# A change to a kernel

A Trainium2 kernel in raw Bass. Each change is traced through the code before it is run; then its result is given, and at the end why.

## The inputs

From the reference program:

~~~python
kernel_name = 'mk_conv_preact_d4_conv_nchw512_r2_dc5b54'
~~~

The reference program's inputs, by name, type and shape:

~~~text
x: float32 [32, 256, 28, 28]
L0_conv_gate_w: float32 [8, 256]
L0_conv_gate_b: float32 [8]
L0_conv_expert_w: float32 [8, 256, 256]
L1_conv_dw_w: float32 [256, 1, 3, 3]
L1_conv_dw_b: float32 [256]
L1_conv_bn1_g: float32 [256]
L1_conv_bn1_b: float32 [256]
L1_conv_bn1_m: float32 [256]
L1_conv_bn1_v: float32 [256]
L1_conv_pw_w: float32 [256, 256, 1, 1]
L1_conv_pw_b: float32 [256]
L1_conv_bn2_g: float32 [256]
L1_conv_bn2_b: float32 [256]
L1_conv_bn2_m: float32 [256]
L1_conv_bn2_v: float32 [256]
L2_conv_Wqkv: float32 [256, 768]
L2_conv_bqkv: float32 [768]
L2_conv_Wln: float32 [256, 256]
L2_conv_bln: float32 [256]
~~~

## The kernel

This version passes the check below. Parts that the changes do not touch are left out, as marked.

~~~python
from contextlib import ExitStack
import concourse.bass as bass
from concourse import mybir
ALU = mybir.AluOpType
ACT = mybir.ActivationFunctionType
F32 = mybir.dt.float32
F32R = mybir.dt.float32r
BF16 = mybir.dt.bfloat16
AX = mybir.AxisListType
P = 128
IMAGES = 32
C = 256
J = C // P
H = W = 28
HW = H * W
HALF = HW // 2
EXPERTS = 8
# ... lines 18 to 20 left out
TOK = 112
M = HW // TOK
BOX_ROWS = 3
STRIPS = 4
SUB = P // STRIPS
PACKED = EXPERTS // STRIPS
GATE_STEPS = 15
XW = HW + 2
UNROLL = 2
STAGES = 7
# ... lines 31 to 38 left out
QUARTER = HW // STRIPS
GN_SQ, GN_VAR, GN_R, GN_DONE = 1, 2, 3, 4
class Image:
# ... lines 42 to 47 left out
    def times(self, per, more=0):
        if self.pair is None:
            return per * self.offset + more
        return self.pair * (per * UNROLL) + (per * self.offset + more)
    @property
    def odd(self):
# ... lines 54 to 61 left out
    def first(self):
# ... lines 63 to 66 left out
class Count:
    def __init__(self, sem, per=1):
        self.sem, self.per = sem, per
    def at(self, image, count=None):
        return image.times(self.per, self.per if count is None else count)
class DmaCount:
    def __init__(self, sems):
        self.sems = sems
    def of(self, image):
        return self.sems[image.odd]
    def at(self, image):
        turn = 16 * (image.offset // 2 + 1)
        return turn if image.pair is None else image.pair * 16 + turn
def build(nc, x, gate_wT, gate_b, expert_rows, mix_pattern, dw_w, channel_params, pw_wT, w_qk, b_qk, w_vT, w_ln, group_mean, ident, out):
    with ExitStack() as ctx:
        def sb(name, shape, dt=F32):
            return ctx.enter_context(nc.sbuf_tensor(name, shape, dt))
        def sem(name):
            return ctx.enter_context(nc.semaphore(name))
        def sig(name, per=1):
            return Count(sem(name), per)
# ... lines 88 to 104 left out
        bn_scale = sb("bn_scale", [P, 2, J])
        bn_shift = sb("bn_shift", [P, 2, J])
        bn_tmp = sb("bn_tmp", [P, 2, J])
        qk_mean = sb("qk_mean", [P, J, 2])
        bqk_mean = sb("bqk_mean", [1, 2])
# ... lines 110 to 117 stand in the diff
        h = sb("h", [P, 2, J, HW])
        pw_masked = sb("pw_masked", [P, J, C])
        x2 = sb("x2", [P, 2, J, HW])
        xn2 = sb("xn2", [P, J, HW])
        xn2_parts = sb("xn2_parts", [P, 2, J, HW], F32R)
        q2 = sb("q2", [P, J, HW])
# ... lines 124 to 126 left out
        q4 = fourth[:, 0:J * HW].rearrange("p (j n) -> p j n", j=J)
        junk = sb("junk", [P, M * C], BF16)
# ... lines 129 to 131 left out
        q_parts = sb("q_parts", [P, 2, J, HW], F32R)
        x3 = sb("x3", [P, J, HW])
# ... lines 134 to 136 left out
        wv_ln = x2[:, 1].rearrange("p j n -> p (j n)")[:, 0:2 * J * C].rearrange("p (w j n) -> p w j n", w=2, j=J)
# ... lines 138 to 141 left out
        gn_in = sb("gn_in", [P, 4, 4])
        gn_avg = sb("gn_avg", [P, 4, 4])
# ... lines 144 to 147 left out
        gn_r, gn_s = gn_rs[:, 0], gn_rs[:, 1]
# ... lines 149 to 151 left out
        z = sb("z", [P, EXPERTS])
        zz = sb("zz", [P, 2, EXPERTS, EXPERTS])
        excess = sb("excess", [P, EXPERTS])
        support = sb("support", [P, 2, EXPERTS])
        tau = sb("tau", [P, 4])
# ... lines 157 to 163 stand in the diff
        ymask = sb("ymask", [P, J])
        k_sum = sb("k_sum", [TOK, M])
        k_eps = sb("k_eps", [TOK, M])
        k_rec = sb("k_rec", [TOK, M])
        k_rec2 = sb("k_rec2", [TOK, M])
# ... lines 169 to 173 left out
        conv_ps = ctx.enter_context(nc.psum_tensor("conv_ps", [P, 4, 512], F32))
        tile_ps = ctx.enter_context(nc.psum_tensor("tile_ps", [P, 3, 512], F32))
        small_ps = ctx.enter_context(nc.psum_tensor("small_ps", [P, 512], F32))
        held = {name: sem(f"held_{name}") for name in ("dve", "pool", "sp")}
        def hold(eng, name):
            eng.sem_inc(held[name], 1)
# ... lines 180 to 183 left out
        setup_act = sem("setup_act")
        setup_pe = sem("setup_pe")
        setup_pool = sem("setup_pool")
        bias_moved = sem("bias_moved")
        x_loaded = DmaCount([sem("x_loaded_even"), sem("x_loaded_odd")])
# ... lines 189 to 195 stand in the diff
        mean_column = sig("mean_column")
# ... lines 197 to 203 stand in the diff
        dw_step = [sig(f"dw_step{j}", TAPS) for j in range(J)]
        h_ready = sig("h_ready", J)
        h_over_sum = sig("h_over_sum", J)
        hmask_step = sig("hmask_step")
        pw_masked_ready = sig("pw_masked_ready", J)
        pw_mm = sig("pw_mm", J)
        y_ready = sig("y_ready", J)
        y_over_sum = sig("y_over_sum", J)
# ... lines 212 to 251 left out
        x_dram = x.rearrange("b (j p) h w -> b p j (h w)", p=P)
        out_dram = out.rearrange("b (j p) h w -> b p j (h w)", p=P)
        def half(j):
            return slice(j * P, (j + 1) * P)
        def split(tile):
            return tile.rearrange("p (a n) -> p a n", a=2)
# ... lines 258 to 262 left out
        def x3_of(E):
            return x1[:, E.odd] if E.pair is None and E.offset == IMAGES - 1 else x3[:]
        def image_rows(tile):
            return tile.rearrange("p (h w) -> p h w", w=W)
        def conv_banks(j):
            return conv_ps[:, 2 * j:2 * j + 2, 0:HALF]
        def run(eng, step):
            first, last = 8, IMAGES - 2
            for t in range(-1, first):
                step(Image(None, t))
            with eng.Fori(first // UNROLL, last // UNROLL) as pair:
# ... lines 274 to 280 left out
        gate_loads = [
            (gmean[:], group_mean),
            (gate_w_sb[:], gate_wT.rearrange("(j p) k -> p j k", p=P)),
            (gate_b_sb[:], gate_b[None, :].to_broadcast([P, EXPERTS])),
# ... lines 285 to 292 left out
            (dw_sb[:], dw_w.rearrange("(j p) a b c -> p j (a b c)", p=P)),
            (idn[:], ident),
            (pw_sb[:], pw_wT.rearrange("(j p) o -> p j o", p=P)),
        ]
# ... lines 297 to 303 stand in the diff
                sp.dma_start(dst, src).then_inc(w_loaded, 16)
            for g in range(PACKED):
                for s in range(STRIPS):
                    sp.dma_start(expert_sb[:, g, s, :], expert_rows[:, g, s, :]).then_inc(experts_loaded, 16)
            def step(t):
                Z, E, F = t + 1, t - 4, t - 5
                if Z.active and (Z.pair is not None or Z.offset > 0):
# ... lines 311 to 317 stand in the diff
                    sp.dma_start(out_dram[E.times(1)], x3[:]).then_inc(stored.of(E), 16)
                if F.in_tail:
                    for j in range(J):
                        sp.wait_ge(tail_step.sem, tail_step.at(F - (IMAGES - TAIL), 5 * (j + 1)))
                        sp.dma_start(out_dram[F.offset][:, j, :], x3_of(F)[:, j, :]).then_inc(tail_stored, 16)
            run(sp, step)
            sp.wait_ge(tail_stored, 16 * J * TAIL)
            for last in (Image(None, IMAGES - TAIL - 2), Image(None, IMAGES - TAIL - 1)):
                sp.wait_ge(stored.of(last), stored.at(last))
                for rows in rows_added:
                    sp.wait_ge(rows.of(last), rows.at(last))
        @block.tensor
        def _(pe):
            def setup():
                pe.wait_ge(w_loaded, LOADED)
                for i in range(J):
                    for d in range(J):
                        mm = nc.tensor.matmul(tile_ps[:, 0, i * C:(i + 1) * C], wvT_sb[:, d, half(i)],
                                              wln_sb[:, d, :], start=(d == 0), stop=(d == J - 1))
                mm.then_inc(setup_pe, 1)
                for o in range(J):
                    for d in range(J):
                        mm = nc.tensor.matmul(tile_ps[:, 1, o:o + 1], wln_sb[:, d, half(o)], bv_col[:, d:d + 1],
# ... lines 341 to 344 left out
                for d in range(J):
                    mm = nc.tensor.matmul(tile_ps[:, 2, 0:C], bv_col[:, d:d + 1].to_broadcast([P, P]), wln_sb[:, d, :],
                                          start=(d == 0), stop=(d == J - 1))
                mm.then_inc(setup_pe, 1)
# ... lines 349 to 358 left out
            def group_means(Z, A, C_, E):
                if A.active:
                    pe.wait_ge(gate_step.sem, gate_step.at(A, 4))
                elif A.started:
# ... lines 363 to 368 stand in the diff
                        pe.wait_ge(gn_sums[layer].sem, gn_sums[layer].at(img))
                nc.tensor.matmul(small_ps[:, 0:16], gmean[:], gn_in[:].rearrange("p l n -> p (l n)"), start=True,
                                 stop=True).then_inc(gn_mm.sem, 1)
            def gate_logits(A):
                pe.wait_ge(gn_read.sem, gn_read.at(A))
                pe.wait_ge(gate_step.sem, gate_step.at(A, 3))
                for j in range(J):
                    mm = nc.tensor.matmul(small_ps[:, 0:EXPERTS], ones[:], gate_in[:, j, :], start=(j == 0),
                                          stop=(j == J - 1))
                mm.then_inc(gate_mm.sem, 1)
            def conv_tile(j, parts, first=True, last=True):
                for i, (wt, act) in enumerate(parts):
                    for a in range(2):
                        mm = nc.tensor.matmul(conv_ps[:, 2 * j + a, 0:HALF], wt[:, half(j)],
                                              act[:, a * HALF:(a + 1) * HALF],
                                              start=(first and i == 0), stop=(last and i == len(parts) - 1),
                                              skip_group_check=True)
                return mm
            def by_parts(wt, act):
                return [(wt[:, u, i, :], act[:, v, i, :]) for i in range(J) for u, v in ((0, 0), (0, 1), (1, 0))]
            def to_tokens(b, bank, source):
                for s, m in enumerate(PAIRS[b]):
                    for i in range(J):
                        mm = nc.tensor.transpose(tile_ps[0:TOK, bank, s * C + i * P:s * C + (i + 1) * P],
                                                 source[:, i, m * TOK:(m + 1) * TOK], idn[:])
                return mm
            def key_sums(D):
# ... lines 396 to 399 left out
                for n in range(2 * M):
                    m, strip = n % M, n % STRIPS
                    weight, keys, cols = (k_rec[:, m:m + 1], k2, slice(0, C)) if n < M else (k_rec2[:, m:m + 1], k4, slice(C, 2 * C))
                    mm = nc.tensor.matmul(tile_ps[strip * SUB:(strip + 1) * SUB, KSUM_BANK, cols],
                                          weight.to_broadcast([TOK, SUB]), keys[:, m, :], start=(m < STRIPS),
                                          stop=(m + STRIPS >= M), skip_group_check=True)
                mm.then_inc(ksum_mm.sem, 1)
            def key_norms(E):
                pe.wait_ge(ksum_read.sem, ksum_read.at(E))
                for c in range(J):
                    mm = nc.tensor.matmul(tile_ps[:, KSUM_BANK, c:c + 1], k_rows[:, 1, half(c)], ones[:, 0:1], start=True,
                                          stop=True, skip_group_check=True)
                mm.then_inc(knorm_mm.sem, 1)
            def attention_weights(E):
                pe.wait_ge(kx_lo.sem, kx_lo.at(E))
                pe.wait_ge(ksum_read.sem, ksum_read.at(E))
                for c in range(J):
                    dst = tile_ps[:, ATTN_BANK, c * C:(c + 1) * C]
                    nc.tensor.matmul(dst, k_rows[:, 0, half(c)], bv_ln[:], start=True, stop=False)
                    for i in range(J):
                        for u, v in ((0, 0), (0, 1), (1, 0)):
                            mm = nc.tensor.matmul(dst, kx_parts[:, u, i, half(c)], w_out[:, v, i, :], start=False,
                                                  stop=(i == J - 1 and u == 1))
                mm.then_inc(attn_w_mm.sem, 1)
            def value_out(B, D, E, F, j):
                wait_free((B, x1_ready, j + 1), (D, y_ready, j + 1), (E, q2_ready, j + 1))
                conv_tile(j, by_parts(w_out, xn2_parts), last=False).then_inc(value_mm.sem, 1)
            def attention_out(E, j):
                pe.wait_ge(attn_lo.sem, attn_lo.at(E))
                pe.wait_ge(q_lo.sem, q_lo.at(E))
                conv_tile(j, by_parts(attn_parts, q_parts), first=False).then_inc(attn_mm.sem, 1)
            def pointwise(C_, halves):
                pe.wait_ge(h_ready.sem, h_ready.at(C_))
                pe.wait_ge(pw_masked_ready.sem, pw_masked_ready.at(C_))
                for j in halves:
                    wait_free((C_ - 1, q2_ready, j + 1), (C_ + 1, x1_ready, j + 1))
                    conv_tile(j, [(pw_masked[:, i, :], h[:, C_.odd, i, :]) for i in range(J)]).then_inc(pw_mm.sem, 1)
            def keys(D):
                pe.wait_ge(xn2_lo.sem, xn2_lo.at(D))
                before = [[(D - 1, attn_lo, J)], [(D - 1, kx_lo, 1)], [(D - 1, knorm_read, 1)], [(D, k2_ready, 2)]]
                for b in range(4):
                    wait_free(*before[b])
                    for s, m in enumerate(PAIRS[b]):
                        dst = tile_ps[0:TOK, K_BANK[b], s * C:(s + 1) * C]
                        nc.tensor.matmul(dst, ones16[:], bqk16[:, C:2 * C], start=True, stop=False)
                        for i in range(J):
                            for u, v in ((0, 0), (0, 1), (1, 0)):
                                mm = nc.tensor.matmul(dst, xn2_parts[:, u, i, m * TOK:(m + 1) * TOK],
                                                      wqk[:, v, i, C:2 * C], start=False, stop=(i == J - 1 and u == 1))
                    mm.then_inc(k_mm.sem, 1)
# ... lines 450 to 453 left out
            def query_sums(D):
                pe.wait_ge(q4_ready.sem, q4_ready.at(D))
                pe.wait_ge(xT_ready.sem, xT_ready.at(D, 4))
                for j in range(J):
                    for s in range(STRIPS):
                        mm = nc.tensor.matmul(tile_ps[s * SUB:(s + 1) * SUB, Q4_BANK, 0:QUARTER], ones[:, 0:SUB],
                                              q4[:, j, s * QUARTER:(s + 1) * QUARTER], start=(j == 0), stop=(j == J - 1),
                                              skip_group_check=True)
                mm.then_inc(q4_sum.sem, 1)
            def query_scales(D):
                pe.wait_ge(alpha_step.sem, alpha_step.at(D))
                pe.wait_ge(xT_ready.sem, xT_ready.at(D, 6))
                for a in range(2):
                    for s in range(2):
                        row = (2 * a + s) * SUB
                        mm = nc.tensor.matmul(tile_ps[:, ALPHA_BANK[a], s * QUARTER:(s + 1) * QUARTER],
                                              idn[:, row:row + 1].to_broadcast([P, P]), q_alpha[:, 1, :], start=True,
                                              stop=True)
                    mm.then_inc(alpha_mm.sem, 1)
# ... lines 473 to 478 left out
            def mix_experts(A):
                pe.wait_ge(experts_loaded, EXPERTS_LOADED)
                pe.wait_ge(gate_step.sem, gate_step.at(A))
                for g in range(PACKED):
                    for s in range(STRIPS):
                        mm = nc.tensor.matmul(small_ps[s * SUB:(s + 1) * SUB, :], mix_w[:, g, :], expert_sb[:, g, s, :],
# ... lines 485 to 501 stand in the diff
                pe.wait_ge(xT_ready.sem, xT_ready.at(D))
                for i in range(J):
                    for m in range(M):
                        mm = nc.tensor.matmul(tile_ps[:, KX_BANK, i * C:(i + 1) * C], xT[:, m, half(i)], k2[:, m, :],
                                              start=(m == 0), stop=(m == M - 1))
                mm.then_inc(kx_mm.sem, 1)
            def step(t):
                Z, A, B, C_, D, E, F = (t + 1 - n for n in range(STAGES))
                if E.active:
                    value_out(B, D, E, F, 0)
                    key_norms(E)
                    attention_weights(E)
                    value_out(B, D, E, F, 1)
                if A.active:
                    gate_logits(A)
                if t.first:
# ... lines 518 to 534 left out
                if t.first:
# ... lines 536 to 540 left out
                if t.pair is not None or t.offset < IMAGES + STAGES - 3:
                    group_means(Z, A, C_, E)
            run(pe, step)
        @block.vector
        def _(dve):
# ... lines 546 to 550 left out
            def parts_of(dst, source):
                did(nc.vector.tensor_copy(dst[:, 0], source))
                did(nc.vector.tensor_tensor(dst[:, 1], source, dst[:, 0].bitcast(F32), ALU.subtract))
            dve.wait_ge(gate_loaded, GATE_LOADED)
            def setup_weights():
                dve.wait_ge(w_loaded, LOADED)
                for j in range(J):
                    for s in range(2):
                        cols = slice(s * C, (s + 1) * C)
                        did(nc.vector.tensor_reduce(qk_mean[:, j, s:s + 1], wqk_raw[:, j, cols], AX.X, ALU.add))
                        did(nc.vector.tensor_scalar(qk_mean[:, j, s:s + 1], qk_mean[:, j, s:s + 1], 1.0 / C, None, ALU.mult))
                        did(nc.vector.tensor_scalar(wqk_raw[:, j, cols], wqk_raw[:, j, cols], qk_mean[:, j, s:s + 1], None,
                                                    ALU.subtract))
                for s in range(2):
                    cols = slice(s * C, (s + 1) * C)
                    did(nc.vector.tensor_reduce(bqk_mean[:, s:s + 1], bqk_row[:, cols], AX.X, ALU.add))
                    did(nc.vector.tensor_scalar(bqk_mean[:, s:s + 1], bqk_mean[:, s:s + 1], 1.0 / C, None, ALU.mult))
                    did(nc.vector.tensor_scalar(bqk_row[:, cols], bqk_row[:, cols], bqk_mean[:, s:s + 1], None,
                                                ALU.subtract))
                did(nc.vector.tensor_copy(bqk_parts[:, 0, :], bqk_row))
                did(nc.vector.tensor_tensor(bqk_rest[:, 0, :], bqk_row, bqk_parts[:, 0, :], ALU.subtract))
# ... lines 572 to 590 left out
            def variances(A):
# ... lines 592 to 596 left out
                nc.vector.tensor_tensor(gn_sq[:], mean, mean, ALU.mult).then_inc(gn.sem, 1)
                dve.wait_ge(gn.sem, gn.at(A, GN_SQ))
                nc.vector.scalar_tensor_tensor(gn_var[:], mean_sq, GN_EPS, gn_sq[:], ALU.add,
                                               ALU.subtract).then_inc(gn.sem, 1)
            def scales_shifts(A):
                dve.wait_ge(gn_sqrt.sem, gn_sqrt.at(A))
                nc.vector.reciprocal(gn_r, gn_sd[:]).then_inc(gn.sem, 1)
                dve.wait_ge(gn.sem, gn.at(A, GN_R))
                nc.vector.scalar_tensor_tensor(gn_s, gn_avg[:, :, 0:2], -1.0, gn_r, ALU.mult,
                                               ALU.mult).then_inc(gn.sem, 1)
            def box_scale(A, F):
# ... lines 608 to 610 left out
                nc.vector.tensor_scalar(box_rs[:], gn_rs[:, :, 3, :], 1.0 / TAPS, None, ALU.mult).then_inc(box_scaled.sem, 1)
            def gate_logits(A):
                s = gate_step
                dve.wait_ge(gn.sem, gn.at(A))
                nc.vector.scalar_tensor_tensor(pooled[:, 0, :], gn_in[:, 0, 0:2], 1.0 / HW, gn_r[:, 0, :], ALU.mult,
                                               ALU.mult).then_inc(s.sem, 1)
                dve.wait_ge(s.sem, s.at(A, 1))
                nc.vector.tensor_tensor(pooled[:, 1, :], pooled[:, 0, :], gn_s[:, 0, :], ALU.add).then_inc(s.sem, 1)
                dve.wait_ge(s.sem, s.at(A, 2))
                nc.vector.tensor_tensor(gate_in[:], gate_w_sb[:],
                                        pooled[:, 1, :].unsqueeze(2).to_broadcast([P, J, EXPERTS]),
                                        ALU.mult).then_inc(s.sem, 1)
            def sparsemax(A):
                s = gate_step
                dve.wait_ge(gate_mm.sem, gate_mm.at(A))
                nc.vector.tensor_tensor(z[:], small_ps[:, 0:EXPERTS], gate_b_sb[:], ALU.add).then_inc(s.sem, 1)
                dve.wait_ge(s.sem, s.at(A, 4))
                nc.vector.tensor_tensor(zz[:, 0], z[:].unsqueeze(1).to_broadcast([P, EXPERTS, EXPERTS]),
                                        z[:].unsqueeze(2).to_broadcast([P, EXPERTS, EXPERTS]),
                                        ALU.subtract).then_inc(s.sem, 1)
# ... lines 631 to 633 left out
                nc.vector.tensor_reduce(excess[:], zz[:, 1], AX.X, ALU.add).then_inc(s.sem, 1)
                dve.wait_ge(s.sem, s.at(A, 7))
                nc.vector.tensor_scalar(support[:, 0, :], excess[:], 1.0, None, ALU.is_lt).then_inc(s.sem, 1)
                nc.vector.scalar_tensor_tensor(support[:, 1, :], excess[:], 1.0, z[:], ALU.is_lt,
                                               ALU.mult).then_inc(s.sem, 1)
                dve.wait_ge(s.sem, s.at(A, 9))
                nc.vector.tensor_reduce(tau[:, 0:2], support[:], AX.X, ALU.add).then_inc(s.sem, 1)
# ... lines 641 to 643 left out
                nc.vector.scalar_tensor_tensor(tau[:, 3:4], tau[:, 1:2], 1.0, tau[:, 2:3], ALU.subtract,
                                               ALU.mult).then_inc(s.sem, 1)
                dve.wait_ge(s.sem, s.at(A, 12))
                nc.vector.scalar_tensor_tensor(gate[:], z[:], tau[:, 3:4], mix_const[:, 0:EXPERTS], ALU.subtract,
                                               ALU.mult).then_inc(s.sem, 1)
                dve.wait_ge(s.sem, s.at(A, 13))
                nc.vector.tensor_reduce(gate_own[:], gate[:].rearrange("p (g k) -> p g k", g=PACKED), AX.X,
                                        ALU.add).then_inc(s.sem, 1)
# ... lines 652 to 655 left out
                nc.vector.scalar_tensor_tensor(mix_w[:], gate_own[:].unsqueeze(2).to_broadcast([P, PACKED, SUB]), zeros[:],
                                               mix_const[:, EXPERTS:].unsqueeze(1).to_broadcast([P, PACKED, SUB]),
                                               ALU.max, ALU.mult).then_inc(s.sem, 1)
            def depthwise(B, turns):
                for j, tap in TAP_TURNS[turns]:
                    if tap == 0:
                        dve.wait_ge(xpad_ready.sem, xpad_ready.at(B, j + 1))
                        if (B - 2).active:
                            dve.wait_ge(pw_mm.sem, pw_mm.at(B - 2))
                    acc = h[:, B.odd, j, :].rearrange("p (h w) -> p h w", w=W)
                    view = xpad[:, j, tap // 3:tap // 3 + H, tap % 3:tap % 3 + W]
                    scalar = dw_sb[:, j, tap:tap + 1]
                    if tap == 0:
                        dve.wait_ge(w_loaded, LOADED)
                        ins = nc.vector.tensor_scalar(acc, view, scalar, None, ALU.mult)
                    else:
                        dve.wait_ge(dw_step[j].sem, dw_step[j].at(B, tap))
                        ins = nc.vector.scalar_tensor_tensor(acc, view, scalar, acc, ALU.mult, ALU.add)
                    ins.then_inc(dw_step[j].sem, 1)
            def h_mask(C_):
                dve.wait_ge(h_over_sum.sem, h_over_sum.at(C_))
# ... lines 677 to 679 left out
            def make_x2(C_):
                dve.wait_ge(y_ready.sem, y_ready.at(C_))
                dve.wait_ge(y_over_sum.sem, y_over_sum.at(C_))
                nc.vector.tensor_scalar(ymask[:], y_over[:], 0.0, None, ALU.is_gt).then_inc(ymask_step.sem, 1)
                dve.wait_ge(ymask_step.sem, ymask_step.at(C_))
                for j in range(J):
# ... lines 686 to 691 stand in the diff
                for j in range(J):
# ... lines 693 to 699 stand in the diff
                    dve.wait_ge(stored.of(E - 1), stored.at(E - 1))
                for j in range(J):
                    if (E - 1).active:
                        dve.wait_ge(x3pad_ready.sem, x3pad_ready.at(E - 1, j + 1))
                    dve.wait_ge(attn_mm.sem, attn_mm.at(E, j + 1))
                    nc.vector.scalar_tensor_tensor(split(x3_of(E)[:, j, :]), conv_banks(j), b_out[:, j:j + 1],
                                                   split(x2[:, E.odd, j, :]), ALU.add, ALU.add,
                                                   accum_out=gn_in[:, 3, j:j + 1]).then_inc(x3_ready.sem, 1)
            def box_in_tail(F):
                s, turn = tail_step, F - (IMAGES - TAIL)
                for rows in rows_added:
                    last = Image(None, IMAGES - TAIL - 1)
                    dve.wait_ge(rows.of(last), rows.at(last))
                for j in range(J):
# ... lines 714 to 716 left out
                    nc.vector.tensor_tensor(rows[:, 1:1 + H, :], pad[:, 1:1 + H, 0:W], inner, ALU.add).then_inc(s.sem, 1)
                    dve.wait_ge(s.sem, s.at(turn, done + 1))
                    nc.vector.tensor_tensor(rows[:, 1:1 + H, :], rows[:, 1:1 + H, :], pad[:, 1:1 + H, 2:2 + W],
                                            ALU.add).then_inc(s.sem, 1)
                    dve.wait_ge(s.sem, s.at(turn, done + 2))
                    nc.vector.tensor_tensor(inner, rows[:, 0:H, :], rows[:, 1:1 + H, :], ALU.add).then_inc(s.sem, 1)
                    dve.wait_ge(s.sem, s.at(turn, done + 3))
                    nc.vector.tensor_tensor(inner, inner, rows[:, 2:2 + H, :], ALU.add).then_inc(s.sem, 1)
                    dve.wait_ge(s.sem, s.at(turn, done + 4))
                    nc.vector.tensor_tensor(image_rows(out), image_rows(out), inner, ALU.add).then_inc(s.sem, 1)
            def box_row_sums(F):
                dve.wait_ge(x3pad_ready.sem, x3pad_ready.at(F))
                dve.wait_ge(setup_pool, SETUP_POOL)
                if (F - 1).active:
                    for rows in rows_added:
                        dve.wait_ge(rows.of(F - 1), rows.at(F - 1))
                nc.vector.tensor_tensor(*row_operands(0), ALU.add).then_inc(row_step.sem, 1)
                dve.wait_ge(row_step.sem, row_step.at(F, 1))
                nc.vector.tensor_tensor(*row_operands(1), ALU.add).then_inc(row_step.sem, 1)
            def q_low(E):
                for j in range(J):
                    dve.wait_ge(q_hi.sem, q_hi.at(E, j + 1))
                    nc.vector.tensor_tensor(q_parts[:, 1, j, :], q2[:, j, :], q_parts[:, 0, j, :].bitcast(F32),
                                            ALU.subtract).then_inc(q_lo.sem, 1)
# ... lines 741 to 745 left out
            def attention_weights_low(E):
                dve.wait_ge(attn_hi.sem, attn_hi.at(E))
                for c in range(J):
                    nc.vector.scalar_tensor_tensor(attn_parts[:, 1, c, :], tile_ps[:, ATTN_BANK, c * C:(c + 1) * C],
                                                   k_inv[:, 1, c:c + 1], attn_parts[:, 0, c, :].bitcast(F32),
                                                   ALU.mult, ALU.subtract).then_inc(attn_lo.sem, 1)
            def x2_low(D):
                for j in range(J):
                    dve.wait_ge(xn2_hi.sem, xn2_hi.at(D, j + 1))
                    nc.vector.tensor_tensor(xn2_parts[:, 1, j, :], xn2[:, j, :], xn2_parts[:, 0, j, :].bitcast(F32),
                                            ALU.subtract).then_inc(xn2_lo.sem, 1)
            def reciprocal_sums(D):
                dve.wait_ge(k2_ready.sem, k2_ready.at(D))
                nc.vector.tensor_scalar(k_eps[:], k_sum[:], DIV_EPS, None, ALU.add).then_inc(rec_step.sem, 1)
# ... lines 760 to 764 left out
                nc.vector.tensor_tensor(k_rec2[:], k_rec[:], k_rec[:], ALU.mult).then_inc(rec_step.sem, 1)
            def q_scales(D):
                dve.wait_ge(q_root.sem, q_root.at(D))
                nc.vector.tensor_scalar(q_alpha[:, 0, :], q_norm[:], NORM_EPS * DIV_EPS, float(HW) ** 0.5, ALU.max,
                                        ALU.mult).then_inc(alpha_step.sem, 1)
# ... lines 770 to 773 left out
            def scale_q(D):
                for a in range(2):
                    dve.wait_ge(alpha_mm.sem, alpha_mm.at(D, a + 1))
                    tokens = q2[:, :, a * HALF:(a + 1) * HALF]
                    nc.vector.tensor_tensor(tokens, tokens, tile_ps[:, ALPHA_BANK[a], 0:HALF].unsqueeze(1).to_broadcast([P, J, HALF]),
                                            ALU.mult).then_inc(qa_ready.sem, 1)
            def kx_low(E):
                dve.wait_ge(kx_hi.sem, kx_hi.at(E))
                nc.vector.tensor_tensor(kx_parts[:, 1], tile_ps[:, KX_BANK, :].rearrange("p (i c) -> p i c", i=J),
                                        kx_parts[:, 0].bitcast(F32), ALU.subtract).then_inc(kx_lo.sem, 1)
            def step(t):
                Z, A, B, C_, D, E, F = (t + 1 - n for n in range(STAGES))
# ... lines 786 to 793 left out
                    key_norms(E)
                    q_low(E)
                if B.active:
                    depthwise(B, slice(0, 1))
                if E.active:
# ... lines 799 to 804 stand in the diff
                    x2_low(D)
                if E.active:
                    make_x3(E)
                if B.active:
                    depthwise(B, slice(1, 3))
                if C_.active:
                    h_mask(C_)
                if F.in_tail:
# ... lines 813 to 818 stand in the diff
                    depthwise(B, slice(3, 12))
                if D.active:
                    q_scales(D)
                if C_.active:
                    make_x2(C_)
                if B.active and not D.active:
                    depthwise(B, slice(12, None))
# ... lines 826 to 829 left out
                if B.active and D.active:
                    depthwise(B, slice(12, None))
# ... lines 832 to 835 left out
        def _(act):
# ... lines 837 to 850 left out
            def sum_squares(layer, img, source, ready):
                for j in range(J):
                    act.wait_ge(ready.sem, ready.at(img, j + 1))
                    nc.scalar.activation(junk[:, j * HW:(j + 1) * HW], source[:, j, :], ACT.Square,
                                         accum_out=gn_in[:, layer, 2 + j:3 + j]).then_inc(gn_sums[layer].sem, 1)
            def normalise(A, layer, outs, source, signal):
                act.wait_ge(gn.sem, gn.at(A))
                for j in range(J):
                    nc.scalar.activation(outs[j], source[j], ACT.Identity, bias=gn_s[:, layer, j:j + 1],
                                         scale=gn_r[:, layer, j:j + 1]).then_inc(signal.sem, 1)
            def normalise_x2(A, D):
# ... lines 862 to 864 left out
                normalise(A, 2, [xn2[:, j, :] for j in range(J)], [x2[:, D.odd, j, :] for j in range(J)], xn2_ready)
            def normalise_x3(F):
# ... lines 867 to 870 left out
                act.wait_ge(box_scaled.sem, box_scaled.at(F))
                for j in range(J):
                    nc.scalar.activation(x3pad[:, j, 1:1 + H, 1:1 + W], image_rows(x3_of(F)[:, j, :]),
                                         ACT.Identity, bias=box_rs[:, 1, j:j + 1],
# ... lines 875 to 900 stand in the diff
                act.wait_ge(qa_ready.sem, qa_ready.at(D))
                for j in range(J):
                    nc.scalar.copy(q_parts[:, 0, j, :], q2[:, j, :]).then_inc(q_hi.sem, 1)
            def copy_tokens(D, tiles):
# ... lines 905 to 907 left out
                for m in tiles:
                    act.wait_ge(xT_mm.sem, xT_mm.at(D, m // 2 + 1))
                    nc.scalar.activation(xT[:, m, :], tile_ps[0:TOK, XT_BANK[m // 2], m % 2 * C:(m % 2 + 1) * C],
                                         ACT.Identity, scale=k_rec[:, m:m + 1]).then_inc(xT_ready.sem, 1)
            def key_rows(E):
# ... lines 913 to 915 left out
                nc.scalar.copy(k_rows[:], tile_ps[:, KSUM_BANK, :].rearrange("p (a c) -> p a c", a=2)).then_inc(ksum_read.sem, 1)
            def key_norms(E):
                act.wait_ge(knorm_mm.sem, knorm_mm.at(E))
                nc.scalar.activation(k_norm[:], tile_ps[:, KSUM_BANK, 0:J], ACT.Sqrt, scale=1.0 / SUB).then_inc(knorm_read.sem, 1)
            def fourth_powers(D):
                act.wait_ge(k2_ready.sem, k2_ready.at(D))
                act.wait_ge(q4_sum.sem, q4_sum.at(D))
                nc.scalar.activation(k4[:], k2[:], ACT.Square).then_inc(k4_ready.sem, 1)
            def attention_weights_high(E):
                act.wait_ge(attn_w_mm.sem, attn_w_mm.at(E))
                act.wait_ge(kinv_step.sem, kinv_step.at(E))
                for c in range(J):
                    nc.scalar.activation(attn_parts[:, 0, c, :], tile_ps[:, ATTN_BANK, c * C:(c + 1) * C],
                                         ACT.Identity, scale=k_inv[:, 1, c:c + 1]).then_inc(attn_hi.sem, 1)
            def x2_high(D):
# ... lines 931 to 933 left out
                for j in range(J):
                    nc.scalar.copy(xn2_parts[:, 0, j, :], xn2[:, j, :]).then_inc(xn2_hi.sem, 1)
            def relu_h(B, j):
                act.wait_ge(dw_step[j].sem, dw_step[j].at(B))
                nc.scalar.activation(h[:, B.odd, j, :], h[:, B.odd, j, :], ACT.Relu, bias=bn_shift[:, 0, j:j + 1],
                                     scale=bn_scale[:, 0, j:j + 1]).then_inc(h_ready.sem, 1)
# ... lines 940 to 955 stand in the diff
                    act.wait_ge(x3_ready.sem, x3_ready.at(C_ - 2))
                act.wait_ge(pw_mm.sem, pw_mm.at(C_, j + 1))
                nc.scalar.activation(split(x2[:, C_.odd, j, :]), conv_banks(j), ACT.Relu,
                                     bias=bn_shift[:, 1, j:j + 1],
                                     scale=bn_scale[:, 1, j:j + 1]).then_inc(y_ready.sem, 1)
            def square_k(D, m):
# ... lines 962 to 965 left out
                nc.scalar.activation(k2[:, m, :], tile_ps[0:TOK, K_BANK[m // 2], m % 2 * C:(m % 2 + 1) * C], ACT.Square,
                                     accum_out=k_sum[:, m:m + 1]).then_inc(k2_ready.sem, 1)
            def square_q(D):
                if (D - 1).active:
                    act.wait_ge(q_lo.sem, q_lo.at(D - 1))
                for j in range(J):
                    act.wait_ge(q_mm.sem, q_mm.at(D, j + 1))
                    nc.scalar.activation(split(q2[:, j, :]), conv_banks(j), ACT.Square,
                                         bias=bq_col[:, j:j + 1]).then_inc(q2_ready.sem, 1)
            def fourth_powers_q(D):
                if (D - 1).active:
                    act.wait_ge(ksum_mm.sem, ksum_mm.at(D - 1))
                for j in range(J):
                    act.wait_ge(q2_ready.sem, q2_ready.at(D, j + 1))
                    nc.scalar.activation(q4[:, j, :], q2[:, j, :], ACT.Square).then_inc(q4_ready.sem, 1)
# ... lines 981 to 985 left out
            def kx_high(E):
# ... lines 987 to 989 left out
                nc.scalar.copy(kx_parts[:, 0], tile_ps[:, KX_BANK, :].rearrange("p (i c) -> p i c", i=J)
                               ).then_inc(kx_hi.sem, 1)
            def step(t):
                Z, A, B, C_, D, E, F = (t + 1 - n for n in range(STAGES))
# ... lines 994 to 1016 left out
                if C_.active:
                    sum_over_h(C_, 1)
                if t.first:
                    setup()
# ... lines 1021 to 1028 stand in the diff
                    fourth_powers_q(D)
                if C_.active:
                    relu_y(C_, 0)
                    sum_over_y(C_, 0)
                    relu_y(C_, 1)
# ... lines 1034 to 1037 left out
                if E.active:
                    junk_free((Z, gn_sums[0]))
                    sum_squares(3, E, x3_of(E), x3_ready)
                if D.active:
                    fourth_powers(D)
                if C_.active:
                    junk_free((E, gn_sums[3]), (Z, gn_sums[0]))
# ... lines 1045 to 1050 stand in the diff
                if D.active:
                    q_high(D)
                    kx_high(D)
            run(act, step)
        @block.gpsimd
        def _(pool):
# ... lines 1057 to 1063 left out
            nc.gpsimd.memset(gn_in[:], 0.0).then_inc(setup_pool, 1)
            nc.gpsimd.memset(below[:, 0:1], -DW_BELOW).then_inc(setup_pool, 1)
            nc.gpsimd.memset(below[:, 1:2], -PW_BELOW).then_inc(setup_pool, 1)
            def normalise_x1(A, B, C_):
# ... lines 1068 to 1070 left out
                    for count in dw_step:
                        pool.wait_ge(count.sem, count.at(C_))
                hold(pool, "pool")
                for j in range(J):
                    nc.gpsimd.tensor_scalar(xpad[:, j, 1:1 + H, 1:1 + W],
# ... lines 1076 to 1081 stand in the diff
                for n in range(BOX_ROWS):
                    if n:
                        pool.wait_ge(rows_added[n - 1].of(F), rows_added[n - 1].at(F))
                    hold(pool, "pool")
                    rows = row_sums[:, :, n:n + H, :].rearrange("p j h w -> p j (h w)")
                    pool.dma_start(out_dram[F.times(1)], rows, accum_op=ALU.add).then_inc(rows_added[n].of(F), 16)
            def mask_weights(C_):
# ... lines 1089 to 1092 left out
                hold(pool, "pool")
                for j in range(J):
                    nc.gpsimd.tensor_scalar(pw_masked[:, j, :], pw_sb[:, j, :], hmask[:, j:j + 1], 0.0, ALU.mult,
                                            ALU.add).then_inc(pw_masked_ready.sem, 1)
            def step(t):
                Z, A, B, C_, D, E, F = (t + 1 - n for n in range(STAGES))
                if B.active:
                    normalise_x1(A, B, C_)
                if C_.active:
# ... lines 1102 to 1107 stand in the diff
SETUP_DVE = SETUP_BN + 10 + 2 + 2 + 3
SETUP_CENTRED = 12 + 6
SETUP_POOL = 10
K_BANK, XT_BANK, KX_BANK = [0, 1, 2, 0], [1, 2, 0, 1], 1
Q4_BANK, ALPHA_BANK, KSUM_BANK, ATTN_BANK = 2, [0, 2], 2, 0
def kernel(x, L0_conv_gate_w, L0_conv_gate_b, L0_conv_expert_w, L1_conv_dw_w, L1_conv_dw_b, L1_conv_bn1_g,
# ... lines 1114 to 1119 left out
    group_mean = ((c[:, None] // GROUP) == (c[None, :] // GROUP)).astype(np.float32) / (GROUP * HW)
# ... lines 1121 to 1151 left out
~~~

## The check

Each version is built for the chip and then run in the instruction-level simulator with its race detector on. The run must end, and the outputs must be finite and agree with the reference within bounds. A version can fail by a data race, a semaphore race, a deadlock, NaN or inf, wrong values, a read of memory that it has not written, or a refusal by the build. The simulator fills memory that was never written with NaN and refuses most reads of bytes that still belong to an earlier tile. The race detector takes semaphore waits and drains, with what follows from them, as order. Queue order serves between TensorE's matmuls and transposes, except in the row-tile case below; on another engine it does not order a compute instruction's write after an earlier compute instruction's read, whatever the distance. It also counts as data races, when nothing orders them, two engines on one PSUM bank and 32-partition quadrant, reads included; two matmuls from different row tiles of one tiling mode into one bank and quadrant; and two Pool instructions in which different Q7 cores both read or both write the same 16 partitions, the cores being counted from each operand's start partition. A wait on an engine's compute instruction covers its earlier compute instructions. Most reads of SBUF or PSUM bytes last written under another tensor's name are refused, padding included.

## Change 1, to the kernel above

~~~diff
--- before.py
+++ after.py
@@ -110,8 +110,9 @@
         bq_col = sb("bq_col", [P, J])
         b_out = sb("b_out", [P, J])
         bv_ln = sb("bv_ln", [P, C])
-        x0 = sb("x0", [P, 2, J, XW])
-        mixed = sb("mixed", [P, J * C])
+        x0 = sb("x0", [P, 2, J, HW])
+        x0_parts = sb("x0_parts", [P, 2, J, XW], F32R)
+        mixed_parts = sb("mixed_parts", [P, 2, J * C], F32R)
         mix_w = sb("mix_w", [P, PACKED, SUB])
         x1 = sb("x1", [P, 2, J, HW])
         xpad = sb("xpad", [P, J, PH, PW])
@@ -157,7 +158,7 @@
         gate = sb("gate", [P, EXPERTS])
         gate_own = sb("gate_own", [P, PACKED])
         below = sb("below", [P, 2])
-        over = sb("over", [P, 2, J, HW], BF16)
+        over = sb("over", [P, 2, HW], BF16)
         h_over = sb("h_over", [P, J])
         hmask = sb("hmask", [P, J])
         y_over = sb("y_over", [P, J])
@@ -189,7 +190,7 @@
         stored = DmaCount([sem("stored_even"), sem("stored_odd")])
         rows_added = [DmaCount([sem(f"rows{n}_added_even"), sem(f"rows{n}_added_odd")]) for n in range(BOX_ROWS)]
         gn = sig("gn", GN_DONE)
-        gn_sums = [sig(f"gn_sums{n}", 2 * J if n == 0 else J) for n in range(4)]
+        gn_sums = [sig(f"gn_sums{n}", J) for n in range(4)]
         gn_mm = sig("gn_mm")
         gn_read = sig("gn_read")
         gn_sqrt = sig("gn_sqrt")
@@ -197,7 +198,11 @@
         gate_step = sig("gate_step", GATE_STEPS)
         gate_mm = sig("gate_mm")
         mix_mm = sig("mix_mm")
-        mixed_ready = sig("mixed_ready", J)
+        mixed_hi = sig("mixed_hi", J)
+        mixed_lo = sig("mixed_lo", J)
+        mean_low = sig("mean_low")
+        x0_hi = sig("x0_hi", J)
+        x0_lo = sig("x0_lo", J)
         conv0_mm = sig("conv0_mm", J)
         x1_ready = sig("x1_ready", J)
         xpad_ready = sig("xpad_ready", J)
@@ -297,7 +302,7 @@
         GATE_LOADED, LOADED, EXPERTS_LOADED = 16 * len(gate_loads), 16 * len(loads), 16 * PACKED * STRIPS
         @block.sync
         def _(sp):
-            sp.dma_start(x0[:, 0, :, 0:HW], x_dram[0]).then_inc(x_loaded.sems[0], 16)
+            sp.dma_start(x0[:, 0], x_dram[0]).then_inc(x_loaded.sems[0], 16)
             for dst, src in gate_loads:
                 sp.dma_start(dst, src).then_inc(gate_loaded, 16)
             for dst, src in loads:
@@ -311,7 +316,7 @@
                     if (Z - 2).active:
                         sp.wait_ge(x1_ready.sem, x1_ready.at(Z - 2))
                         hold(sp, "sp")
-                    sp.dma_start(x0[:, Z.odd, :, 0:HW], x_dram[Z.times(1)]).then_inc(x_loaded.of(Z), 16)
+                    sp.dma_start(x0[:, Z.odd], x_dram[Z.times(1)]).then_inc(x_loaded.of(Z), 16)
                 if E.active and not E.in_tail:
                     sp.wait_ge(x3_ready.sem, x3_ready.at(E))
                     hold(sp, "sp")
@@ -363,6 +368,7 @@
                     pe.wait_ge(gn_read.sem, gn_read.at(A))
                 if Z.active:
                     pe.wait_ge(gn_sums[0].sem, gn_sums[0].at(Z))
+                    pe.wait_ge(x0_hi.sem, x0_hi.at(Z))
                 for img, layer, made in ((A, 1, x1_ready), (C_, 2, x2_ready), (E, 3, x3_ready)):
                     if img.active:
                         pe.wait_ge(made.sem, made.at(img))
@@ -485,17 +491,20 @@
                                               start=(g == 0), stop=(g == PACKED - 1), skip_group_check=True)
                 mm.then_inc(mix_mm.sem, 1)
             def mixed_conv(A):
-                pe.wait_ge(mean_column.sem, mean_column.at(A))
-                pe.wait_ge(mixed_ready.sem, mixed_ready.at(A))
+                pe.wait_ge(mean_low.sem, mean_low.at(A))
+                pe.wait_ge(x0_lo.sem, x0_lo.at(A))
+                pe.wait_ge(mixed_lo.sem, mixed_lo.at(A))
                 for j in range(J):
                     wait_free((A - 2, y_ready, j + 1), (A - 1, x1_ready, j + 1))
-                    for i in range(J):
-                        for a in range(2):
-                            more = a
-                            mm = nc.tensor.matmul(conv_ps[:, 2 * j + a, 0:HALF + more],
-                                                  mixed[:, i * C + j * P:i * C + (j + 1) * P],
-                                                  x0[:, A.odd, i, a * HALF:(a + 1) * HALF + more],
-                                                  start=(i == 0), stop=(i == J - 1), skip_group_check=True)
+                    for n, (u, v) in enumerate(((0, 0), (0, 1), (1, 0))):
+                        for i in range(J):
+                            for a in range(2):
+                                width = HALF + 2 * a
+                                mm = nc.tensor.matmul(conv_ps[:, 2 * j + a, 0:width],
+                                                      mixed_parts[:, u, i * C + j * P:i * C + (j + 1) * P],
+                                                      x0_parts[:, v, i, a * HALF:a * HALF + width],
+                                                      start=(n == 0 and i == 0), stop=(u == 1 and i == J - 1),
+                                                      skip_group_check=True)
                     mm.then_inc(conv0_mm.sem, 1)
             def keys_x(D):
                 pe.wait_ge(k2_ready.sem, k2_ready.at(D))
@@ -686,6 +695,17 @@
                     y = x2[:, C_.odd, j, :]
                     nc.vector.scalar_tensor_tensor(y, y, ymask[:, j:j + 1], x1[:, C_.odd, j, :], ALU.mult, ALU.add,
                                                    accum_out=gn_in[:, 2, j:j + 1]).then_inc(x2_ready.sem, 1)
+            def mean_lows(A):
+                dve.wait_ge(mean_column.sem, mean_column.at(A))
+                nc.vector.tensor_tensor(x0_parts[:, 1, :, HW:XW], gn_avg[:, 0, 0:2].unsqueeze(2).to_broadcast([P, J, 2]),
+                                        x0_parts[:, 0, :, HW:XW].bitcast(F32), ALU.subtract).then_inc(mean_low.sem, 1)
+            def mixed_low(A):
+                for i in range(J):
+                    dve.wait_ge(mixed_hi.sem, mixed_hi.at(A, i + 1))
+                    cols = slice(i * C, (i + 1) * C)
+                    nc.vector.scalar_tensor_tensor(mixed_parts[:, 1, cols], small_ps[:, cols], gn_r[:, 0, i:i + 1],
+                                                   mixed_parts[:, 0, cols].bitcast(F32), ALU.mult,
+                                                   ALU.subtract).then_inc(mixed_lo.sem, 1)
             def make_x1(A):
                 if (A - 2).active:
                     dve.wait_ge(x2_ready.sem, x2_ready.at(A - 2))
@@ -693,7 +713,7 @@
                     dve.wait_ge(conv0_mm.sem, conv0_mm.at(A, j + 1))
                     shift = conv_ps[:, 2 * j + 1, HALF:HALF + 1]
                     nc.vector.scalar_tensor_tensor(split(x1[:, A.odd, j, :]), conv_banks(j), shift,
-                                                   split(x0[:, A.odd, j, 0:HW]), ALU.subtract, ALU.add,
+                                                   split(x0[:, A.odd, j, :]), ALU.subtract, ALU.add,
                                                    accum_out=gn_in[:, 1, j:j + 1]).then_inc(x1_ready.sem, 1)
             def make_x3(E):
                 if (E - 1).active and not (E - 1).in_tail:
@@ -799,6 +819,7 @@
                     attention_weights_low(E)
                 if A.active:
                     sparsemax(A)
+                    mean_lows(A)
                 if t.first:
                     setup_weights()
                 if D.active:
@@ -813,6 +834,8 @@
                     box_in_tail(F)
                 elif F.active:
                     box_row_sums(F)
+                if A.active:
+                    mixed_low(A)
                 if D.active:
                     reciprocal_sums(D)
                 if B.active:
@@ -875,26 +898,32 @@
                                          scale=box_rs[:, 0, j:j + 1]).then_inc(x3pad_ready.sem, 1)
             def mean_columns(A):
                 act.wait_ge(gn_read.sem, gn_read.at(A))
-                nc.scalar.copy(x0[:, A.odd, :, HW], gn_avg[:, 0, 0:2]).then_inc(mean_column.sem, 1)
+                if (A - 1).active:
+                    act.wait_ge(conv0_mm.sem, conv0_mm.at(A - 1))
+                nc.scalar.copy(x0_parts[:, 0, :, HW:XW], gn_avg[:, 0, 0:2].unsqueeze(2).to_broadcast([P, J, 2])
+                               ).then_inc(mean_column.sem, 1)
             def scaled_mix(A):
                 act.wait_ge(gn.sem, gn.at(A))
                 act.wait_ge(mix_mm.sem, mix_mm.at(A))
                 if (A - 1).active:
                     act.wait_ge(conv0_mm.sem, conv0_mm.at(A - 1))
                 for i in range(J):
-                    nc.scalar.activation(mixed[:, i * C:(i + 1) * C], small_ps[:, i * C:(i + 1) * C], ACT.Identity,
-                                         scale=gn_r[:, 0, i:i + 1]).then_inc(mixed_ready.sem, 1)
-            def x0_sum(Z, n):
-                func, first = ((ACT.Square, 2), (ACT.Identity, 0))[n // J]
-                j = n % J
-                if n == 0:
+                    nc.scalar.activation(mixed_parts[:, 0, i * C:(i + 1) * C], small_ps[:, i * C:(i + 1) * C], ACT.Identity,
+                                         scale=gn_r[:, 0, i:i + 1]).then_inc(mixed_hi.sem, 1)
+            def x0_squares(Z, j):
+                if j == 0:
                     act.wait_ge(x_loaded.of(Z), x_loaded.at(Z))
                     if (Z - 1).active:
                         act.wait_ge(gate_step.sem, gate_step.at(Z - 1, 1))
-                if n >= J:
-                    act.wait_ge(gn_sums[0].sem, gn_sums[0].at(Z, n - J + 1))
-                nc.scalar.activation(junk[:, j * HW:(j + 1) * HW], x0[:, Z.odd, j, 0:HW], func,
-                                     accum_out=gn_in[:, 0, first + j:first + j + 1]).then_inc(gn_sums[0].sem, 1)
+                nc.scalar.activation(junk[:, j * HW:(j + 1) * HW], x0[:, Z.odd, j, :], ACT.Square,
+                                     accum_out=gn_in[:, 0, 2 + j:3 + j]).then_inc(gn_sums[0].sem, 1)
+            def x0_high(Z):
+                act.wait_ge(x_loaded.of(Z), x_loaded.at(Z))
+                if (Z - 1).active:
+                    act.wait_ge(conv0_mm.sem, conv0_mm.at(Z - 1))
+                for j in range(J):
+                    nc.scalar.activation(x0_parts[:, 0, j, 0:HW], x0[:, Z.odd, j, :], ACT.Identity,
+                                         accum_out=gn_in[:, 0, j:j + 1]).then_inc(x0_hi.sem, 1)
             def q_high(D):
                 if (D - 1).active:
                     act.wait_ge(attn_mm.sem, attn_mm.at(D - 1))
@@ -940,16 +969,18 @@
             def sum_over_h(B, j):
                 if (B - 1).active:
                     act.wait_ge(hmask_step.sem, hmask_step.at(B - 1))
-                    act.wait_ge(h_over_sum.sem, h_over_sum.at(B - 1, j + 1))
+                if j or (B - 1).active:
+                    act.wait_ge(h_over_sum.sem, h_over_sum.at(B, j))
                 act.wait_ge(h_ready.sem, h_ready.at(B, j + 1))
-                nc.scalar.activation(over[:, 0, j, :], h[:, B.odd, j, :], ACT.Relu, bias=below[:, 0:1],
+                nc.scalar.activation(over[:, 0, :], h[:, B.odd, j, :], ACT.Relu, bias=below[:, 0:1],
                                      accum_out=h_over[:, j:j + 1]).then_inc(h_over_sum.sem, 1)
             def sum_over_y(C_, j):
                 if (C_ - 1).active:
                     act.wait_ge(ymask_step.sem, ymask_step.at(C_ - 1))
-                    act.wait_ge(y_over_sum.sem, y_over_sum.at(C_ - 1, j + 1))
+                if j or (C_ - 1).active:
+                    act.wait_ge(y_over_sum.sem, y_over_sum.at(C_, j))
                 act.wait_ge(y_ready.sem, y_ready.at(C_, j + 1))
-                nc.scalar.activation(over[:, 1, j, :], x2[:, C_.odd, j, :], ACT.Relu, bias=below[:, 1:2],
+                nc.scalar.activation(over[:, 1, :], x2[:, C_.odd, j, :], ACT.Relu, bias=below[:, 1:2],
                                      accum_out=y_over[:, j:j + 1]).then_inc(y_over_sum.sem, 1)
             def relu_y(C_, j):
                 if (C_ - 2).active:
@@ -1021,8 +1052,8 @@
                 for m in range(M):
                     if D.active:
                         square_k(D, m)
-                    if Z.active and 0 < m <= 2 * J:
-                        x0_sum(Z, m - 1)
+                    if Z.active and 0 < m <= J:
+                        x0_squares(Z, m - 1)
                 if D.active:
                     square_q(D)
                     copy_tokens(D, range(6))
@@ -1045,6 +1076,8 @@
                     sum_squares(2, C_, x2[:, C_.odd], x2_ready)
                 if t.first:
                     act.wait_ge(setup_dve, SETUP_DVE)
+                if Z.active:
+                    x0_high(Z)
                 if A.active:
                     junk_free((C_, gn_sums[2]), (Z, gn_sums[0]))
                     sum_squares(1, A, x1[:, A.odd], x1_ready)
@@ -1076,6 +1109,13 @@
                                             x1[:, B.odd, j, :].rearrange("p (h w) -> p h w", w=W),
                                             gn_r[:, 1, j:j + 1], gn_s[:, 1, j:j + 1], ALU.mult,
                                             ALU.add).then_inc(xpad_ready.sem, 1)
+            def x0_low(Z):
+                for j in range(J):
+                    pool.wait_ge(x0_hi.sem, x0_hi.at(Z, j + 1))
+                    if j == 0:
+                        hold(pool, "pool")
+                    nc.gpsimd.tensor_tensor(x0_parts[:, 1, j, 0:HW], x0[:, Z.odd, j, :], x0_parts[:, 0, j, 0:HW].bitcast(F32),
+                                            ALU.subtract).then_inc(x0_lo.sem, 1)
             def add_rows(F):
                 pool.wait_ge(row_step.sem, row_step.at(F))
                 pool.wait_ge(stored.of(F), stored.at(F))
@@ -1102,6 +1142,8 @@
                     mask_weights(C_)
                 if F.active and not F.in_tail:
                     add_rows(F)
+                if Z.active:
+                    x0_low(Z)
             run(pool, step)
 SETUP_PARTS = 12 + 6 + 5
 SETUP_BN = SETUP_PARTS + 2
~~~

### Trace

1. Diff by hunk:
 - `x0` narrows to HW. `x0_parts` [P,2,J,XW] and `mixed_parts` [P,2,J*C] are new, both F32R. `mixed` goes.
 - `over` loses its J dimension.
 - `gn_sums[0]` drops from 2J to J.
 - `mixed_ready` is replaced by `mixed_hi`, `mixed_lo`, `mean_low`, `x0_hi`, `x0_lo`.
 - SP loads fill the whole row of `x0`.
 - `group_means` adds a wait on `x0_hi`.
 - `mixed_conv` makes three products into `conv_ps`, with width 392 or 394.
 - DVE gains `mean_lows` and `mixed_low`, and `make_x1` is re-sliced.
 - ACT: `mean_columns`, `scaled_mix`, `x0_squares`, `x0_high`, and new waits on `over`.
 - DVE step gains two calls, ACT step gains `x0_high(Z)`, Pool step gains `x0_low(Z)`.

2. Space. `x0_parts` is 2*2*786*4 = 12576 bytes and `mixed_parts` is 4096. Removed are 2048 of `mixed`, 32 of `x0` and 3136 of `over`. The net is +11456 bytes. The full total cannot be formed from the printed lines, so no fault is shown here.

3. Is `x0` safe against its next load? SP waits `x1_ready.at(Z - 2)`. `make_x1(Z-2)` waits `conv0_mm`, and PE issued that after `x0_lo.at(A)`, which follows `x0_hi`. ACT's squares and high copies and Pool's subtractions of that image are therefore all covered.

4. Is `x0_parts` free when rewritten? `x0_high(Z)` waits `conv0_mm.at(Z - 1)`, J=2 counts per image, so for Z=1 it waits for 2. Pool's `x0_low` waits `x0_hi.at(Z, j+1)`, which carries that order on. `mean_columns(A)` waits `conv0_mm.at(A - 1)`, and `mean_lows` waits `mean_column`. Columns HW:XW are written in both parts before `mean_low` lets PE read. Image 0 has all bytes written under this name: 0:784 by ACT and Pool, 784:786 by ACT and DVE.

5. Convolution. For a=0 the columns are 0:392. For a=1 they are 392:786, width 394, within a 512-column bank. The start flag is set only at n=0, i=0, once for each bank 2j+a. The stop is at (u,v)=(1,0), i=1. The first-matmul clear is per bank, and the two `a` streams use different banks, so neither destroys the other. The shift column HALF accumulates the mean's hi·hi, hi·lo and lo·hi products. Values hold.

6. `gn_in` sums. Columns 0:2 now come from `x0_high`. PE waits `x0_hi.at(Z)` as well as `gn_sums[0].at(Z)`. The prior reader `gate_logits(Z-1)` precedes `conv0_mm(Z-1)` through `gate_step`, so the overwrite is ordered.

7. `over` is now shared by both halves. For B=0, j=0 there is no wait. For B=0, j=1 the wait is for 1. For B=1, j=0 it is `at(B, 0)` = 2. Each write follows the preceding one, and `y` is alike.

8. Deadlock through `x0_high(Z)`? It waits on `conv0_mm(A)` of the same step, which needs `mixed_lo(A)`, `x0_lo(A)` from the previous step, and `mean_low(A)`. DVE's `mixed_low` needs only ACT's `scaled_mix`. The ACT call sites of `scaled_mix` and `mean_columns` are left out. If they come before `copy_tokens`, no cycle forms. The printed lines show no cycle.

9. `small_ps` readers. This is one tensor of [P,512] F32, 2 KiB, a single bank over all four quadrants. ACT runs, for i in 0,1, `nc.scalar.activation(mixed_parts[:, 0, i * C:(i + 1) * C], small_ps[:, i * C:(i + 1) * C], ...).then_inc(mixed_hi.sem, 1)`. DVE runs, for i in 0,1, `dve.wait_ge(mixed_hi.sem, mixed_hi.at(A, i + 1))` and then reads `small_ps[:, cols]`. Can the engines be in the bank together?
 - Image 0: ACT i=0 raises `mixed_hi` to 1. DVE i=0 waits for `at(A,1)` = 1 and reads columns 0:256. ACT i=1 reads columns 256:512 at that time and raises the count to 2.
 - Middle image, offset 5: DVE i=0 waits for 11, while ACT's second read raises the count to 12.
 - Last image, 31: the wait is 63, and the second read gives 64.
 The columns differ, but bank and quadrants are the same. The Trainium skill's PSUM page says that two different engines on one bank × quadrant collide even at disjoint columns, ScalarE read against VectorE read included.

10. Does another wait on DVE cover ACT's second read? In later steps `x2_low(D)` waits `xn2_hi`, which might follow `scaled_mix` on ACT. At the step t=0, however, A is image 0 and B to F are inactive. DVE then runs `gate_logits`, `sparsemax`, `mean_lows`, and `mixed_low`. `sparsemax` waits on PE, on Pool's setup and on itself. `mean_lows` waits on `mean_column`, which closes the question only if `mean_columns` is issued after `scaled_mix`. That call site is left out; `mean_columns` needs only `gn_read`, available before the mix. No printed wait orders the pair.

11. Comparison inside the file: the two other paired PSUM readers, `kx_low` and `attention_weights_low`, wait for `kx_hi.at(E)` and `attn_hi.at(E)`, the full counts. The halves waited one by one in `q_low` and `x2_low` are in SBUF, where no bank rule applies. The new `mixed_low` takes the SBUF form over a PSUM source.

12. Other new uses of `small_ps`: the next PE write comes in `group_means`, after PE has waited `mixed_lo.at(A)` in `mixed_conv`, so both readers have finished. DVE reads one PSUM input only. Pool's `x0_low` has only SBUF operands, starting at partition 0, and both J instructions give the same cores the same partitions.

13. Weighing: buffer reuse, values and accumulation groups close. What remains is DVE's first `mixed_low` read against ACT's second `scaled_mix` read in the one bank of `small_ps`, released by a count of one out of two. The forecast is a data race by PSUM bank conflict, met first at image 0, with the unseen place of `mean_columns` as the only reservation.

Verdict before the run: it fails with a data race (chance of passing: 10 in 100).

### Result

The version failed with a data race.

~~~text
PsumBankConflict: PSUM bank conflict (core 0): DVE READ(small_ps) and the earlier Activation READ(small_ps) both use PSUM bank 7, partitions 0-31, and nothing orders them: the earlier instruction is Activation instruction #22 and engine DVE is only synchronized with Activation instructions through #21.
Prior Instruction I-5943 : ACT Activation out=[dt.float32r@mixed_parts_set+256:[[1024, 128], [1, 256]]] in=[dt.float32@small_ps_set+256:[[512, 128], [1, 256]], 0, dt.float32@gn_rs_set+1:[[16, 128], [1, 1]], 0] func=ActivationFunctionType.Identity  update:S[mixed_hi]++1
Current Instruction I-3945 : DVE TensorScalarPtr wait:S[mixed_hi]>=3 out=[dt.float32r@mixed_parts_set+512:[[1024, 128], [1, 256]]] in=[dt.float32@small_ps_set:[[512, 128], [1, 256]], dt.float32@gn_rs_set:[[16, 128], [1, 1]], dt.float32@mixed_parts_set:[[1024, 128], [1, 256]]] op0=AluOpType.mult reverse0=False op1=AluOpType.subtract reverse1=False apply_transpose=False is_tensor_scalar_addr=False is_scalar_tensor_tensor=True is_tensor_tensor_scan=False negate_second_output=False  update:S[mixed_lo]++1
~~~

## Trying a fix

Step 9 found this fault. The DVE wait `mixed_hi>=3` is `at(A, 1)` for image 1, and Activation #22 is the second `scaled_mix` read, at `small_ps` offset 256. `mixed_low` must wait for the full count before either read, as `kx_low` does.

~~~diff
--- before.py
+++ after.py
@@ -701,6 +701,6 @@
                                         x0_parts[:, 0, :, HW:XW].bitcast(F32), ALU.subtract).then_inc(mean_low.sem, 1)
             def mixed_low(A):
+                dve.wait_ge(mixed_hi.sem, mixed_hi.at(A))
                 for i in range(J):
-                    dve.wait_ge(mixed_hi.sem, mixed_hi.at(A, i + 1))
                     cols = slice(i * C, (i + 1) * C)
                     nc.vector.scalar_tensor_tensor(mixed_parts[:, 1, cols], small_ps[:, cols], gn_r[:, 0, i:i + 1],
~~~

For image 1 the wait becomes 4, so both ACT reads precede both DVE reads. ACT issues its two reads in one loop that needs nothing from `mixed_low`, so the larger count adds no cycle. The next image raises `mixed_hi` only after `conv0_mm`, which follows `mixed_lo`. The remaining risk is a fault hidden in a later image: `mixed_low` follows `make_x3`, while the place of `mixed_conv` in the TensorE step is left out. Chance of passing: 85 in 100.

The patched version passed the check.

The run confirms that waiting for both `mixed_hi` increments closes the reported conflict and that no further fault shows in the simulator; the patched version was not run on a chip. The patch cures the fault and keeps every part of the change. It gives up the overlap of DVE's first read with ACT's second, which is the conflict itself. `kx_low` and `attention_weights_low` already wait for full counts, so the printed lines show no other place to mend.

## Why change 1 failed

The deciding rule comes from the message, and the Trainium skill's PSUM page agrees: two engines on one bank and quadrant need an order, even for two reads at different columns. Before the change, ACT alone read the mixed weights out of `small_ps`. The printed DVE read of that bank, the gate logits in `sparsemax`, comes before those reads: `mix_experts` waits for `gate_step`, and `scaled_mix` waits for `mix_mm`.

A chip could be harmed too, whenever the two reads overlap: the page gives this pairing as a measured `PSUM_COLLISION`, with readers mostly getting wrong data. This kernel on a chip is not run.

The trace in hindsight. Step 9 decided it: one bank, a wait for one count of two, and the second ACT read outside it.

Step 13 is false in "met first at image 0": the reported wait belongs to image 1, since image 0 waits for 1. The printed lines do not show why image 0 was not reported. Step 10's list of DVE's calls is also incomplete: `if t.first:` runs `setup_weights()` between `mean_lows(A)` and `mixed_low(A)`. Both the definition of `first` and part of `setup_weights` are left out, so a covering wait for image 0 there can be neither shown nor excluded.

Step 8 is false in "`mixed_low` needs only ACT's `scaled_mix`": `make_x3(E)` and `h_mask(C_)` stand before it on DVE and have waits of their own. The patched version settles the deadlock doubt in the simulator.

Steps 8 and 10 rested on left-out ACT call sites, and step 10's "might follow" was a guess. The message settles that doubt for image 1: no wait on DVE covered ACT's second read.

To carry over. When a second engine is added as a reader of a PSUM bank and waits per half on the first reader's semaphore, check that this wait, or another one before its first read, covers the first reader's last access to that bank and quadrant. Disjoint columns do not separate the two.
